# Third PSUM pair set and third one-hot set; every table chunk now split into its three bf16 parts by VectorE and ScalarE, with the TensorE subtraction path removed

A Trainium2 kernel in raw Bass, reviewed for correctness before it was run.

## The reference

~~~python
import numpy as np
import jax
import jax.numpy as jnp
def _softmax(x, axis=-1):
    return jax.nn.softmax(x, axis=axis)
def _gelu(x):
    return jax.nn.gelu(x, approximate=True)
def _silu(x):
    return jax.nn.silu(x)
def _sigmoid(x):
    return jax.nn.sigmoid(x)
def _layernorm(x, axis=-1, eps=1e-05):
    m = jnp.mean(x, axis=axis, keepdims=True)
    v = jnp.var(x, axis=axis, keepdims=True)
    return (x - m) / jnp.sqrt(v + eps)
def _scatter_add(tgt, idx, src, axis=0):
    return tgt.at[idx].add(src)
def _segment_sum(src, seg, n):
    return jax.ops.segment_sum(src, seg, n)
kernel_name = 'mk_rec_standalone_d1_rec_r8_12985b'
def setup_inputs(seed: int=0):
    np.random.seed(seed)
    _w = jnp.asarray
    def _rec_inputs():
        import jax
        import jax.numpy as jnp
        _rk = jax.random.key(seed)
        r_ids = jax.random.randint(jax.random.fold_in(_rk, 1), (512, 32, 20), 0, 12500, jnp.int32)
        r_lengths = jax.random.randint(jax.random.fold_in(_rk, 2), (512, 32), 0, 21, jnp.int32)
        return (r_ids, r_lengths)
    r_ids, r_lengths = _rec_inputs()
    def _L0_rec_setup():
        import jax, jax.numpy as jnp
        import numpy as np
        B, F, V, L, E = (512, 32, 12500, 20, 64)
        key = jax.random.key(seed)
        k1, k2, k3 = jax.random.split(key, 3)
        ids = jax.random.randint(k1, (B, F, L), 0, V, dtype=jnp.int64)
        lengths = jax.random.randint(k2, (B, F), 0, L + 1, dtype=jnp.int64)
        tables = jax.random.normal(k3, (F, V, E), dtype=jnp.float32) * 0.02
        return {'ids': ids, 'lengths': lengths, 'tables': tables}
    _L0_rec_all = _L0_rec_setup()
    _L0_rec_in = {k: v for k, v in _L0_rec_all.items() if k in ('tables',)}
    del _L0_rec_all
    return {'r_ids': r_ids, 'r_lengths': r_lengths, 'L0_rec_tables': _L0_rec_in['tables']}
def reference(r_ids, r_lengths, L0_rec_tables):
    import jax
    import jax.numpy as jnp
    def _L0_rec_ref(ids, lengths, tables):
        import jax, jax.numpy as jnp
        import numpy as np
        B, F, V, L, E = (512, 32, 12500, 20, 64)
        F_, V_, E_ = tables.shape
        Bq, _, L_ = ids.shape
        flat = tables.reshape(F_ * V_, E_)
        offs = jnp.arange(F_, dtype=ids.dtype)[None, :, None] * V_
        emb = flat[ids + offs]
        mask = (jnp.arange(L_) < lengths[..., None]).astype(emb.dtype)
        pooled = jnp.einsum('bfle,bfl->bfe', emb, mask)
        out = pooled.reshape(Bq, F_ * E_)
        return jnp.nan_to_num(out)
    y = _L0_rec_ref(r_ids, r_lengths, L0_rec_tables)
    return y
_drawn_inputs = setup_inputs
def setup_inputs(seed=0):
    import zlib
    import numpy as np
    out = dict(_drawn_inputs(seed))
    spreads = {}
    factors = {}
    for name, (base, spread) in spreads.items():
        noise = np.random.default_rng([zlib.crc32(name.encode()), seed]).standard_normal(out[name].shape)
        drawn = base * np.exp(spread * noise) if base else spread * noise
        out[name] = jnp.asarray(drawn.astype(out[name].dtype))
    for name, factor in factors.items():
        out[name] = (out[name] * factor).astype(out[name].dtype)
    return out
~~~

## The kernel before

This version passed the check below.

Parts that the change does not touch are left out, as marked.

~~~python
from contextlib import ExitStack
import concourse.bass as bass
from concourse import mybir
P = 128
M = 19
TRIO = 3
GROUP = 2 * TRIO
SETS = 2
PARTS = 3
CHUNKS = 7
PER_CHUNK = 6
PAIRS = PER_CHUNK // 2
AHEAD = 2
BUFFERS = 8
SLOTS = BUFFERS // 2
PUT_AT = 2
def turn(l):
    return l % 2
PARTED_AT = {2: 16, 5: 28}
HIGH_AT = {0: 9, 1: 12, 2: 19, 3: 22, 4: 24, 5: 25, 6: 34}
PARTED_BY_VECTOR = {4: 0, 5: 1, 7: 3, 9: 4, 11: 6}
MIDDLE_AT = {0: 11, 1: 14, 3: 20, 4: 26, 6: 32}
BY_SCALAR = 3, 6
SQUARES_AT = {1: (0, 1), 3: (2, 3), 5: (4, 5)}, {33: (0, 1), 35: (2, 3), 36: (4, 5)}
ONEHOTS_AT = 7, 37
FIRST_GATHER = 45
PAIR_OF_TILES = 27
PER_BODY = 109
# ... lines 29 to 32 left out
READ_FIRST, READ_SECOND, CLEAN = 1, CHUNKS + 1, CHUNKS + 3
SKIP = 1 << 22
DMA_SCRATCH = 15 * 1024
FMAX = 3.4028234663852886e38
MAGIC = 12582912.0
BYTE_UNIT = 2.0 ** -6
UPPER = 256.0
ALU = mybir.AluOpType
ACT = mybir.ActivationFunctionType
# ... lines 42 to 48 left out
AX_X = mybir.AxisListType.X
def geometry(B, V):
    J = -(-V // P)
    HALF = B // 2
    return J, HALF, 1 + CHUNKS * PER_CHUNK
def build_embedding_bag(nc, ids, lengths, tables, lookup_ids, lookup_lengths, lookup_place, ramps, triangle,
                        out_counted, out_gathered):
    B, F, L = ids.shape
    _, V, E = tables.shape
    J, HALF, GROUPS = geometry(B, V)
    G = F - M
    BLOCKS = B // P
    TILES = BLOCKS * G
    RANKS = TILES * P
    RECORD = L + 1
    WIDE = J * TRIO
    ROOM = -(-WIDE // 4) * 4
    JC = J // CHUNKS
    CE = JC * E
    HALVES = M * 2
    N = HALVES * GROUPS
    P_COLUMNS = GROUPS + 1
    LAST = GROUPS - 1
    EVICTIONS = 1 + CHUNKS * PAIRS
    LAST_BAGS = HALF - LAST * GROUP
    LAST_WORDS = LAST_BAGS // 2
    BODIES = -(-TILES // BUFFERS)
    COLUMNS = BODIES * BUFFERS
    LAST_BODY = TILES - (BODIES - 1) * BUFFERS
    STAGES = 2 * CHUNKS
    assert LAST_BODY in (SLOTS, BUFFERS) and BUFFERS % 2 == 0 and BODIES > 1
    assert sorted(HIGH_AT) == sorted(HIGH_AT, key=HIGH_AT.get) == list(range(CHUNKS))
    assert J % CHUNKS == 0 and GROUPS * GROUP >= HALF and PER_CHUNK % 2 == 0 and CHUNKS * PER_CHUNK == LAST
    assert STAGES % AHEAD == 0 and P_COLUMNS % 2 == 0 and L < 32 and LAST_BAGS == 4 and 2 * EVICTIONS % SETS == 0
    assert L % 4 == 0 and TRIO * L <= 64 and WIDE <= 512 and HALF == 2 * P and 2 * PARTS * E <= 512
    assert (M - 1) * V + J * P <= F * V and F * V + SKIP < 1 << 24
    table_rows = tables.rearrange("f v e -> (f v) e")
    sorted_records = nc.dram_tensor("sorted_records", (RANKS, RECORD), I32, kind="Internal").ap()
    counted_bags = out_counted.rearrange("(h b) n -> h b n", h=2)
    counted_rows = counted_bags[:, 0:LAST * GROUP].rearrange("h (g x s) n -> g s h x n", x=2, s=TRIO)
    STORES = 2 * TRIO + LAST_WORDS
    added_at = {divmod(add_stage(t), STAGES): t for t in range(TILES)}
    assert add_stage(TILES - 1) < M * STAGES
    LEFT = TILES
    with ExitStack() as ctx:
        def sb(name, shape, dt):
            return ctx.enter_context(nc.sbuf_tensor(name, shape, dt))
        def psum(name, shape, dt):
            return ctx.enter_context(nc.psum_tensor(name, shape, dt))
        def sem(name):
            return ctx.enter_context(nc.semaphore(name))
        count_words = [sb(f"counts{h}", [P, J * HALF // 4], I32) for h in range(2)]
        words = [w[:].bitcast(I16).rearrange("p (j w) -> p j w", w=HALF // 2) for w in count_words]
        counts = [w[:].bitcast(F8).rearrange("p (j w x) -> p j w x", w=HALF // 2, x=2) for w in count_words]
        table = sb("table", [P, J * E], F32)
        parts = sb("parts", [P, J, PARTS, E], BF16)
        remains = sb("remains", [P, 2, CE], F32)
        onehot_p = sb("onehot_p", [P, AHEAD, PAIRS + 1, P, 2], BF16)
        onehot_j = sb("onehot_j", [P, AHEAD, PER_CHUNK + 1, ROOM], BF16)
        ramp = sb("ramp", [P, 2 * P + ROOM], F16)
        place = sb("place", [P, 2], F32)
        worth = sb("worth", [P, 2], F16)
        weights = sb("weights", [P, 2], F32)
        minus_j = sb("minus_j", [P, HALVES, PER_CHUNK], F32)
        squares = sb("squares", [P, PER_CHUNK, ROOM], BF16)
        back_a_slot = sb("back_a_slot", [P, 1], F32)
        lane = sb("lane", [P, 1], I32)
        minus_eye = sb("minus_eye", [P, P], BF16)
        p_of = sb("p_of", [P, HALVES, P_COLUMNS], F16)
        j_of = sb("j_of", [P, N], F16)
        pooled = sb("pooled", [P, BLOCKS * E], F32)
        pooled_rows = pooled[:].rearrange("p (h x e) -> p h x e", h=2, x=2)
        row_now = sb("row_now", [P, BUFFERS, RECORD], I32)
        rows = sb("rows", [P, BUFFERS, L * E], F32)
        zeros = sb("zeros", [P, L * E], F32)
        records = sb("records", [P, TILES, RECORD], I32)
        gathered = sb("gathered", [P, BUFFERS * E], F32)
        place_now = sb("place_now", [P, BUFFERS], I32)
# ... lines 127 to 131 left out
        FIRST_HALVES = slice(0, 2)
        OTHER_HALVES = slice(2, HALVES)
# ... lines 134 to 159 left out
        runs_f = until[:, 4 * COLUMNS:(4 + L // 4) * COLUMNS].rearrange("p (t q) -> p t q", t=COLUMNS)
        turn_f, arrival_f = (until[:, 2 * x * COLUMNS:2 * (x + 1) * COLUMNS].rearrange("p (x t) -> p x t", x=2)
                             for x in range(2))
        halves = piece(P + L + 1).bitcast(F16)
        tri, has_sum, before_h = halves[:, 0:2 * P], halves[:, 2 * P:2 * P + L + 1], halves[:, 2 * P + L + 1:2 * (P + L + 1)]
        pairs = [psum(f"pairs{s}", [P, 2, 512], F32) for s in range(SETS)]
        rest = psum("rest", [P, 2, 512], F32)
        sums = [psum(f"sums{h}", [P, 512], F32) for h in range(2)]
        ramps_in = sem("ramps_in")
        first_lookups_in = sem("first_lookups_in")
        other_lookups_in = sem("other_lookups_in")
        lookups_read = sem("lookups_read")
        gather_ids_in = sem("gather_ids_in")
        triangle_in = sem("triangle_in")
        iotas_done = sem("iotas_done")
        prepared = sem("prepared")
        zeros_ready = sem("zeros_ready")
        table_in = [sem(f"table_in{c}") for c in range(CHUNKS)]
        rest_done = sem("rest_done")
        cut_middle_saved = sem("cut_middle_saved")
        high_saved = sem("high_saved")
        eye_ready = sem("eye_ready")
        rest_begun = sem("rest_begun")
        chunk_copied = sem("chunk_copied")
        rest_ready = sem("rest_ready")
        middle_ready = sem("middle_ready")
        low_ready = sem("low_ready")
        low_saved = sem("low_saved")
        parts_ready = sem("parts_ready")
        table_used = sem("table_used")
        onehots_ready = sem("onehots_ready")
        minus_ready = sem("minus_ready")
        squared = sem("squared")
        scalar_onehots = sem("scalar_onehots")
        count_begun = sem("count_begun")
        counted = sem("counted")
        counts_saved = sem("counts_saved")
        products_begun = sem("products_begun")
# ... lines 198 to 218 left out
        IN_HALF = 1 + (CHUNKS - 1) * PER_CHUNK + 1
        def group(f, h, c, i):
            made = 0 if i < 0 else 1 + sum(1 if x == BY_SCALAR[h] else PER_CHUNK for x in range(c))
            return f * (2 * IN_HALF) + (h * IN_HALF + made + max(i, 0))
        def eviction(f, h, c, q):
            return f * (2 * EVICTIONS) + c * PAIRS + (h * EVICTIONS + q + 1)
        def eviction_at(stage, q):
            return eviction(stage // STAGES, stage // CHUNKS % 2, stage % CHUNKS, q)
        def slot(h, c, q):
            return (h * CHUNKS + c) * PAIRS + q
        by_vector = sorted(PARTED_BY_VECTOR.values())
        begun_in = {u: c for c, u in PARTED_AT.items()}
        high_in = {u: c for c, u in HIGH_AT.items()}
        middle_in = {u: c for c, u in MIDDLE_AT.items()}
        PARTED = len(PARTED_AT)
        def parted(f, c):
            return f * PARTED + sorted(PARTED_AT).index(c) + 1
        def whole(c):
            return table[:, c * CE:(c + 1) * CE]
        def both_halves(c):
            return whole(c).rearrange("p (x j e) -> p x j e", x=2, e=E)
        def rest_halves():
            return rest[:, :, 0:CE // 2].rearrange("p x (j e) -> p x j e", e=E)
        def part_halves(part, c):
            return parts[:, c * JC:(c + 1) * JC, part, :].rearrange("p (x j) e -> p x j e", x=2)
        def part_rows(part, c):
            return parts[:, c * JC:(c + 1) * JC, part, :]
        def table_rows_of(c):
            return whole(c).rearrange("p (j e) -> p j e", e=E)
        def remains_of(c):
            return remains[:, by_vector.index(c) % 2, :].rearrange("p (j e) -> p j e", e=E)
        def upper_half(c, x):
            uppers = whole(c).bitcast(BF16).rearrange("p (n y) -> p n y", y=2)[:, :, 1]
            return uppers[:, x * CE // 2:(x + 1) * CE // 2]
        def lookup_group(c, i):
            return LAST if i < 0 else c * PER_CHUNK + i
        def onehot_set(h, c, i):
            return h % AHEAD if i < 0 else (h * CHUNKS + c) % AHEAD
        def buffer_p(i):
            return (0, 0) if i < 0 else (1 + i // 2, i % 2)
        def pair(h, c, q):
            return pairs[(h * EVICTIONS + c * PAIRS + q + 1) % SETS]
        def sorted_tile(t):
            return TILES - 1 - t // 2 if t % 2 == 0 else t // 2
        def column(t):
            return t % BUFFERS * BODIES + t // BUFFERS
# ... lines 265 to 268 left out
        def _(sp):
            first, other = columns(FIRST_HALVES), columns(OTHER_HALVES)
            sp.dma_start(place[:], lookup_place).then_inc(ramps_in, 16)
            sp.dma_start(look_id[:, first], lookup_ids[:, first]).then_inc(first_lookups_in, 16)
            sp.dma_start(look_len[:, first], lookup_lengths[:, first]).then_inc(first_lookups_in, 16)
            sp.dma_start(ramp[:, 0:2 * P + WIDE], ramps).then_inc(ramps_in, 16)
            def load(f, c):
                src = table_rows[f * V:f * V + J * P, :].rearrange("(p j) e -> p (j e)", j=J)
                sp.dma_start(whole(c), src[:, c * CE:(c + 1) * CE]).then_inc(table_in[c], 16)
            def reload(f, c):
                if c < CHUNKS - 1:
                    sp.wait_ge(table_used, (f - 1) * (CHUNKS - 1) + c + 1)
                else:
                    sp.wait_ge(sums_done, 2 * f)
# ... lines 283 to 325 left out
        def _(pool):
# ... lines 327 to 351 left out
            def gather(b, k):
# ... lines 353 to 358 left out
                with ExitStack() as deeper:
                    for l in range(L):
                        if l > 1:
                            deeper.enter_context(pool.If(n > l))
                        if l % 2 == 0:
                            pool.wait_ge(counted, start + since(l))
                            pool.sem_inc(fill_begun, 1)
                        nc.gpsimd.indirect_dma_start(
                            out=rows[:, k, l * E:(l + 1) * E], out_offset=None, in_=table_rows,
                            in_offset=bass.IndirectOffsetOnAxis(ap=row_now[:, k, l:l + 1], axis=0),
                            bounds_check=last_row, oob_is_err=False).then_inc(rows_in[k][turn(l)], 16)
            def put(b, x):
                pool.wait_ge(gathered_ready, b * 2 + (x + 1))
# ... lines 372 to 392 left out
        def _(act):
            act.dma_start(len_tile.rearrange("p (k f) -> p k f", k=BLOCKS),
                          lengths[:, M:F].rearrange("(k p) f -> p k f", p=P)).then_inc(lengths_in, 16)
            act.dma_start(tri, triangle).then_inc(triangle_in, 16)
            act.dma_start(id_tile, ids[:, M:F, :].rearrange("(k p) f l -> p k (f l)", p=P)).then_inc(gather_ids_in, 16)
            def save_counts(f, h, c, q):
                act.wait_ge(counted, eviction(f, h, c, q) + 1)
                if q < 0:
                    dst = words[h][:, :, LAST * TRIO:LAST * TRIO + LAST_WORDS]
                    src = pair(h, c, q)[:, 0, 0:WIDE].rearrange("p (j b) -> p j b", b=TRIO)[:, :, 0:LAST_WORDS]
                else:
                    g = lookup_group(c, 2 * q)
                    dst = words[h][:, :, g * TRIO:(g + 2) * TRIO].rearrange("p j (t b) -> p j t b", t=2)
                    src = pair(h, c, q)[:, :, 0:WIDE].rearrange("p t (j b) -> p j t b", b=TRIO)
                nc.scalar.activation(dst, src, ACT.Copy).then_inc(counts_saved, 1)
            def copy_chunk(f, c):
                if f == 0 and c == min(PARTED_AT):
                    act.wait_ge(rest_begun, 1)
                elif parted(f, c) > 1:
                    act.wait_ge(low_saved, parted(f, c) - 1)
                act.wait_ge(table_in[c], f * 16 + 16)
                nc.scalar.activation(rest_halves(), both_halves(c), ACT.Copy).then_inc(chunk_copied, 1)
            def save_high(f, c):
                act.wait_ge(table_in[c], f * 16 + 16)
                uppers = whole(c).bitcast(I16).rearrange("p (j e y) -> p j e y", e=E, y=2)[:, :, :, 1]
                nc.scalar.activation(part_rows(0, c).bitcast(I16), uppers, ACT.Copy).then_inc(high_saved, 1)
            def save_middle(f, c):
                act.wait_ge(rest_ready, parted(f, c))
                nc.scalar.activation(part_halves(1, c), rest_halves(), ACT.Copy).then_inc(middle_ready, 1)
            def save_low(f, c):
                act.wait_ge(low_ready, parted(f, c))
                nc.scalar.activation(part_halves(2, c), rest_halves(), ACT.Copy).then_inc(low_saved, 1)
            def save_cut_middle(f, c):
                act.wait_ge(rest_done, f * len(by_vector) + by_vector.index(c) + 1)
                nc.scalar.activation(part_rows(1, c), remains_of(c), ACT.Copy).then_inc(cut_middle_saved, 1)
            def square(f, h, i):
                made = nc.scalar.activation(squares[:, i, :], ramp[:, 2 * P:], ACT.Square, bias=minus_j[:, 2 * f + h, i:i + 1])
                if i == PER_CHUNK - 1:
                    made.then_inc(squared, 1)
            def scalar_chunk(f, h):
                s = onehot_set(h, BY_SCALAR[h], 0)
                act.wait_ge(squared, f * 2 + (h + 1))
                nc.scalar.activation(onehot_j[:, s, 1:, :], squares[:], ACT.Relu, bias=weights[:, 0:1],
                                     scale=weights[:, 1:2]).then_inc(scalar_onehots, 1)
            for f in range(M):
                if f < 2:
                    act.wait_ge(minus_ready, 2 * f + 2)
                for h in range(2):
                    save_counts(f, h, 0, -1)
                    for c in range(CHUNKS):
                        for q in range(PAIRS):
                            save_counts(f, h, c, q)
                            u = slot(h, c, q)
                            if u - 2 in begun_in:
                                save_low(f, begun_in[u - 2])
                            if u - 1 in begun_in:
                                save_middle(f, begun_in[u - 1])
                            if u in begun_in:
                                copy_chunk(f, begun_in[u])
                            if u == ONEHOTS_AT[h]:
                                scalar_chunk(f, h)
                            for i in SQUARES_AT[h].get(u, ()):
                                square(f, h, i)
                            if u in high_in:
                                save_high(f, high_in[u])
# ... lines 458 to 460 left out
        def _(pe):
            def count(f, h, c, q):
                n = eviction(f, h, c, q)
                free = n - (SETS - 2 if h == 0 and c == 0 and q < 1 else SETS - 1)
                if not known(free, 1):
                    pe.wait_ge(counts_saved, free)
                for x in range(1 if q < 0 else 2):
                    i = -1 if q < 0 else 2 * q + x
                    if i < 0 or c != BY_SCALAR[h]:
                        pe.wait_ge(onehots_ready, group(f, h, c, i) + 1)
                    elif i == 0:
                        pe.wait_ge(onehots_ready, group(f, h, c, i) + 1)
                        pe.wait_ge(scalar_onehots, f * 2 + (h + 1))
                        pe.sem_inc(count_begun, 1)
                    s = onehot_set(h, c, i)
                    k, side = buffer_p(i)
                    last = nc.tensor.matmul(pair(h, c, q)[:, x, 0:WIDE], onehot_p[:, s, k, :, side],
                                            onehot_j[:, s, i + 1, 0:WIDE], start=True, stop=True)
                last.then_inc(counted, 1)
            def multiply(h, j0, j1):
                for j in range(j0, j1):
                    for k in range(HALF // P):
                        last = nc.tensor.matmul(sums[h][:, k * PARTS * E:(k + 1) * PARTS * E],
                                                counts[h][:, j, :, k], parts[:, j].rearrange("p t e -> p (t e)"),
                                                start=(j == 0 and k == 0), stop=(j == J - 1), skip_group_check=True)
                if j1 == J:
                    last.then_inc(sums_done, 1)
                elif h == 1 and j1 % JC == 0:
                    last.then_inc(table_used, 1)
            def begin_rest():
                pe.wait_ge(eye_ready, 1)
                pe.wait_ge(ramps_in, 32)
                for x in range(2):
                    last = nc.tensor.matmul(rest[:, x, :], minus_eye[:], ramp[:, 0:512], start=True, stop=True)
                last.then_inc(rest_begun, 1)
            def take_away(part, c, done):
                for x in range(2):
                    taken = part_halves(1, c)[:, x] if part else upper_half(c, x)
                    last = nc.tensor.matmul(rest[:, x, 0:CE // 2], minus_eye[:], taken,
                                            start=False, stop=True, skip_group_check=True)
                last.then_inc(done, 1)
            def part_table(f, u):
                if u - 2 in begun_in:
                    pe.wait_ge(middle_ready, parted(f, begun_in[u - 2]))
                    take_away(1, begun_in[u - 2], low_ready)
                if u - 1 in begun_in:
                    pe.wait_ge(chunk_copied, parted(f, begun_in[u - 1]))
                    take_away(0, begun_in[u - 1], rest_ready)
            def phase(f, h, with_counts=True, with_products=True):
                if with_counts:
                    count(f, h, 0, -1)
                if with_products:
                    pe.wait_ge(counts_saved, eviction(f, h, 0, -1))
                    free = 2 * f + (h - 1)
                    if not known(free, 1):
                        pe.wait_ge(sums_read, free)
                    pe.sem_inc(products_begun, 1)
                for c in range(CHUNKS):
                    for q in range(PAIRS):
                        if with_counts:
                            count(f, h, c, q)
                        if with_products:
                            if h == 1 and q == 0:
                                pe.wait_ge(high_saved, f * CHUNKS + (c + 1))
                                if c in PARTED_AT:
                                    pe.wait_ge(low_saved, parted(f, c))
                                else:
                                    pe.wait_ge(parts_ready, f * (CHUNKS - PARTED) + by_vector.index(c) + 1)
                                pe.sem_inc(products_begun, 1)
                            multiply(1 - h, c * JC + q * JC // PAIRS, c * JC + (q + 1) * JC // PAIRS)
                        if with_counts:
                            part_table(f, slot(h, c, q))
            def rank_lengths():
                pe.wait_ge(triangle_in, 16)
                pe.wait_ge(length_counts, 1)
                nc.tensor.matmul(sums[0][:, 0:L + 1], tri[:, 0:P], has_sum, start=True, stop=False)
                nc.tensor.matmul(sums[0][:, 0:L + 1], tri[:, P:2 * P], before_h, start=False, stop=True)
                nc.tensor.matmul(sums[1][:, 0:L + 1], tri[:, P:2 * P], before_h, start=True, stop=True).then_inc(ranked, 1)
            rank_lengths()
            begin_rest()
            phase(0, 0, with_products=False)
            phase(0, 1)
            with pe.Fori(1, M) as f:
                for h in range(2):
                    phase(f, h)
            phase(M, 0, with_counts=False)
        @block.vector
        def _(dve):
            done = [0]
            def step(ins):
                done[0] += 1
                ins.then_inc(prepared, 1)
                dve.wait_ge(prepared, done[0])
            def rows_of_block(k):
                idx = records[:, k * G:(k + 1) * G, 0:L]
                lens = len_tile[:, k * G:(k + 1) * G].unsqueeze(2).to_broadcast([P, G, L])
                if k:
                    dve.wait_ge(records_ready, k)
                nc.vector.tensor_tensor(masked, position, lens, ALU.is_ge)
                step(nc.vector.tensor_tensor(idx, id_tile[:, k, :].rearrange("p (f l) -> p f l", l=L), first_row, ALU.add))
                nc.vector.scalar_tensor_tensor(out=idx, in0=masked, scalar=float(SKIP), in1=idx,
                                               op0=ALU.mult, op1=ALU.add).then_inc(records_ready, 1)
            def by_value(x):
                return x.rearrange("p (v t) -> p v t", t=TILES)
# ... lines 565 to 576 left out
            def rank_bags():
                dve.wait_ge(ranked, 1)
                step(nc.vector.scalar_tensor_tensor(out=shift, in0=sums[0][:, 0:L + 1], scalar=-1.0, in1=before,
                                                    op0=ALU.add, op1=ALU.subtract))
# ... lines 581 to 586 left out
            def find_depths():
# ... lines 588 to 599 left out
                for k in range(BUFFERS):
                    mine = slice(column(k), column(k) + BODIES)
                    for x in range(2):
                        nc.vector.tensor_tensor_scan(arrival_f[:, x, mine], turn_f[:, x, mine], turn_f[:, x, mine], 0.0,
                                                     ALU.add, ALU.max).then_inc(scanned, 1)
                dve.wait_ge(scanned, 2 * BUFFERS)
                step(nc.vector.tensor_scalar(arrival[:], arrival_f, 16.0, None, ALU.mult))
                dve.sem_inc(depths_ready, 1)
            def columns_of_lookups(halves):
# ... lines 609 to 620 left out
                for h in range(2):
                    c = BY_SCALAR[h]
                    these = slice(halves.start + h, halves.stop, 2)
                    of_half = j_of[:].rearrange("p (h g) -> p h g", g=GROUPS)[:, these, c * PER_CHUNK:(c + 1) * PER_CHUNK]
                    nc.vector.tensor_scalar(minus_j[:, these, :], of_half, -1.0, None, ALU.mult).then_inc(minus_ready, 1)
            def weigh_lookups():
                moved = 2 * L - 0.5
                nc.vector.tensor_scalar(worth[:, 0:1], lane[:], 63.5, UPPER - 1, ALU.is_gt, ALU.mult)
                nc.vector.tensor_scalar(worth[:, 1:2], lane[:], moved, UPPER - 1, ALU.is_gt, ALU.mult)
                step(nc.vector.tensor_scalar(back_a_slot[:], lane[:], moved, None, ALU.is_gt))
                nc.vector.scalar_tensor_tensor(out=back_a_slot[:], in0=lane[:], scalar=63.5, in1=back_a_slot[:],
                                               op0=ALU.is_gt, op1=ALU.subtract)
                step(nc.vector.tensor_scalar(worth[:], worth[:], 1.0, None, ALU.add))
                nc.vector.tensor_copy(weights[:, 0:1], worth[:, 0:1])
                nc.vector.tensor_scalar(weights[:, 1:2], worth[:, 0:1], -1.0, None, ALU.mult)
            def negate_eye():
                dve.wait_ge(ramps_in, 32)
                nc.vector.tensor_scalar(minus_eye[:], ramp_twice[:, :, 0], lane[:], -1.0, ALU.is_equal,
                                        ALU.mult).then_inc(eye_ready, 1)
            def prepare(c):
                if c == 0:
                    rank_bags()
                    dve.wait_ge(gather_ids_in, 16)
                if c < BLOCKS:
                    rows_of_block(c)
                elif c == BLOCKS:
                    find_depths()
                elif c == BLOCKS + 1:
                    dve.wait_ge(other_lookups_in, 32)
                    columns_of_lookups(OTHER_HALVES)
                    dve.sem_inc(lookups_read, 1)
            ramp_twice = ramp[:, 0:2 * P].rearrange("p (n x) -> p n x", x=2)
            def single(f, h):
                if f:
                    dve.wait_ge(counted, eviction(f - 1, h, 0, -1) + 1)
                n = (2 * f + h) * GROUPS + LAST
                s = onehot_set(h, 0, -1)
                nc.vector.tensor_scalar(onehot_p[:, s, 0, :, 0], ramp_twice[:, :, 0], p_of[:, 2 * f + h, LAST:LAST + 1], None,
                                        ALU.is_equal)
                nc.vector.tensor_scalar(onehot_j[:, s, 0, :], ramp[:, 2 * P:], j_of[:, n:n + 1], worth[:, 1:2],
                                        ALU.is_equal, ALU.mult).then_inc(onehots_ready, 1)
            def onehots(f, h, c, i):
                n = (2 * f + h) * GROUPS + lookup_group(c, i)
                s = onehot_set(h, c, i)
                if i == 0:
                    stage = f * STAGES + h * CHUNKS + c
                    if stage >= AHEAD:
                        dve.wait_ge(counted, eviction_at(stage - AHEAD, PAIRS - 1) + 1)
                    of_chunk = p_of[:, 2 * f + h, c * PER_CHUNK:(c + 1) * PER_CHUNK].rearrange("p (k x) -> p k x", x=2)
                    made = nc.vector.tensor_tensor(onehot_p[:, s, 1:, :, :],
                                                   ramp_twice.unsqueeze(1).to_broadcast([P, PAIRS, P, 2]),
                                                   of_chunk.unsqueeze(2).to_broadcast([P, PAIRS, P, 2]), ALU.is_equal)
                    if c == BY_SCALAR[h]:
                        made.then_inc(onehots_ready, 1)
                if c == BY_SCALAR[h]:
                    return
                nc.vector.tensor_scalar(onehot_j[:, s, i + 1, :], ramp[:, 2 * P:], j_of[:, n:n + 1], worth[:, 0:1],
                                        ALU.is_equal, ALU.mult).then_inc(onehots_ready, 1)
            def cut_rest(f, c):
                dve.wait_ge(table_in[c], f * 16 + 16)
                uppers = whole(c).bitcast(BF16).rearrange("p (j e y) -> p j e y", e=E, y=2)[:, :, :, 1]
                nc.vector.tensor_tensor(remains_of(c), table_rows_of(c), uppers, ALU.subtract).then_inc(rest_done, 1)
            def cut_low(f, c):
                dve.wait_ge(cut_middle_saved, f * len(by_vector) + by_vector.index(c) + 1)
                nc.vector.tensor_tensor(part_rows(2, c), remains_of(c), part_rows(1, c),
                                        ALU.subtract).then_inc(parts_ready, 1)
            cleaned = [0]
            def nan_to_num(x):
                w = x.shape[1]
                cleaned[0] += 2
                nc.vector.tensor_tensor(is_nan[:, 0:w], x, x, ALU.not_equal).then_inc(clean_step, 1)
                nc.vector.tensor_scalar(x, x, FMAX, -FMAX, ALU.min, ALU.max).then_inc(clean_step, 1)
                dve.wait_ge(clean_step, cleaned[0])
                return nc.vector.copy_predicated(x, is_nan[:, 0:w], zeros[:, 0:1].to_broadcast([P, w]))
            def read_sums(f, h):
                dve.wait_ge(sums_done, 2 * f + h + 1)
                if h == 0 and f:
                    dve.wait_ge(pooled_stored, f * 16 * STORES)
                nc.vector.tensor_reduce(
                    out=pooled[:, 2 * h * E:2 * (h + 1) * E].rearrange("p (k e) -> p k e", e=E),
                    in_=sums[h][:, 0:2 * PARTS * E].rearrange("p (k t e) -> p k e t", t=PARTS, e=E),
                    axis=AX_X, op=ALU.add).then_inc(sums_read, 1)
            def clean_pooled(f):
                dve.wait_ge(sums_read, 2 * f + 3)
                nc.vector.tensor_scalar(pooled[:], pooled[:], 1.0 / BYTE_UNIT, None, ALU.mult).then_inc(pooled_scaled, 1)
                dve.wait_ge(pooled_scaled, f + 1)
                nan_to_num(pooled[:]).then_inc(pooled_ready, 1)
            def add_rows(t):
                b, k = t // BUFFERS, t % BUFFERS
                if b and k % SLOTS == 0:
                    dve.wait_ge(gathered_stored[k // SLOTS], 16 * SLOTS * b)
                rows_then = [dve.value_load(arrival[0:1, x, column(t):column(t) + 1], min_val=16, max_val=16 * L * BODIES)
                             for x in range(2)]
                for x in range(2):
                    dve.wait_ge(rows_in[k][x], rows_then[x])
                half, quarter = L * E // 2, L * E // 4
                nc.vector.tensor_tensor(rows[:, k, 0:half], rows[:, k, 0:half], rows[:, k, half:], ALU.add).then_inc(
                    halved, 1)
                dve.wait_ge(halved, 2 * t + 1)
                nc.vector.tensor_tensor(rows[:, k, 0:quarter], rows[:, k, 0:quarter], rows[:, k, quarter:half],
                                        ALU.add).then_inc(halved, 1)
                dve.wait_ge(halved, 2 * t + 2)
                nc.vector.tensor_reduce(out=gathered[:, k * E:(k + 1) * E],
                                        in_=rows[:, k, 0:quarter].rearrange("p (l e) -> p e l", e=E),
                                        axis=AX_X, op=ALU.add)
                nc.vector.tensor_copy(place_now[:, k:k + 1], row_now[:, k, L:L + 1]).then_inc(added, 1)
                if (t + 1) % SLOTS == 0:
                    dve.wait_ge(added, t + 1)
                    x = k // SLOTS
                    nan_to_num(gathered[:, x * SLOTS * E:(x + 1) * SLOTS * E]).then_inc(gathered_ready, 1)
            def chunk(f, h, c):
                stage = h * CHUNKS + c
                if c == 0:
                    single(f, h)
                for i in range(PER_CHUNK):
                    onehots(f, h, c, i)
                    if stage in PARTED_BY_VECTOR and i == 1:
                        cut_rest(f, PARTED_BY_VECTOR[stage])
                    if stage - 1 in PARTED_BY_VECTOR and i == 4:
                        cut_low(f, PARTED_BY_VECTOR[stage - 1])
                if f and stage == READ_FIRST:
                    read_sums(f - 1, 0)
                if f and stage == READ_SECOND:
                    read_sums(f - 1, 1)
                if f and stage == CLEAN:
                    clean_pooled(f - 1)
                if (f, stage) in added_at:
                    add_rows(added_at[f, stage])
            nc.vector.memset(ramp[:, 2 * P + WIDE:], 0.0)
            nc.vector.memset(zeros[:], 0.0).then_inc(zeros_ready, 1)
            dve.sem_inc(sums_read, 1)
            dve.wait_ge(iotas_done, 5 + BUFFERS)
            weigh_lookups()
            dve.wait_ge(lengths_in, 16)
            count_lengths()
            negate_eye()
            dve.wait_ge(first_lookups_in, 32)
            columns_of_lookups(FIRST_HALVES)
            for f in range(M):
                for h in range(2):
                    for c in range(CHUNKS):
                        chunk(f, h, c)
                        if f == 0 and h == 0:
                            prepare(c)
            for t in range(LEFT, TILES):
# ... lines 766 to 769 left out
def kernel(r_ids, r_lengths, L0_rec_tables):
# ... lines 771 to 774 left out
    B, F, L = ids.shape
    _, V, E = tables.shape
    J, HALF, GROUPS = geometry(B, V)
    TILES = B // P * (F - M)
# ... lines 779 to 790 left out
    arrays = {
# ... lines 792 to 797 left out
        "ramps": np.tile(ramps, (P, 1)),
# ... lines 799 to 801 left out
    args = [nc.dram_tensor(n, a.shape, mybir.dt.from_np(a.dtype), kind="ExternalInput").ap()
            for n, a in arrays.items()]
    args.append(nc.dram_tensor("out_counted", (B, M * E), F32, kind="ExternalOutput").ap())
    args.append(nc.dram_tensor("out_gathered", (TILES * P, E), F32, kind="ExternalOutput").ap())
# ... lines 806 to 810 left out
~~~

## The change

The change frees the two PSUM banks of `rest` and gives them to the count matmuls as a third `pairs` set. It also adds a third one-hot set, so VectorE and TensorE can run further ahead of ScalarE's evictions. The subtract-by-matmul path (`minus_eye`, `take_away`, `copy_chunk`, `save_middle`, `save_low`) goes away. All seven chunks of each table now follow one route: ScalarE saves the high part, VectorE forms the remainder in one of three `remains` slots, ScalarE rounds the middle part, and VectorE makes the low part two stages later.

~~~diff
--- before.py
+++ after.py
@@ -4,23 +4,24 @@
 P = 128
 M = 19
 TRIO = 3
 GROUP = 2 * TRIO
-SETS = 2
+SETS = 3
 PARTS = 3
 CHUNKS = 7
 PER_CHUNK = 6
 PAIRS = PER_CHUNK // 2
-AHEAD = 2
+AHEAD = 3
 BUFFERS = 8
 SLOTS = BUFFERS // 2
 PUT_AT = 2
 def turn(l):
     return l % 2
-PARTED_AT = {2: 16, 5: 28}
-HIGH_AT = {0: 9, 1: 12, 2: 19, 3: 22, 4: 24, 5: 25, 6: 34}
-PARTED_BY_VECTOR = {4: 0, 5: 1, 7: 3, 9: 4, 11: 6}
-MIDDLE_AT = {0: 11, 1: 14, 3: 20, 4: 26, 6: 32}
+CUT_AT = {4: 0, 5: 1, 6: 2, 8: 3, 9: 4, 10: 5, 11: 6}
+LOW_AT = {stage + 2: c for stage, c in CUT_AT.items()}
+HIGH_AT = {0: 9, 1: 12, 2: 16, 3: 19, 4: 22, 5: 25, 6: 28}
+MIDDLE_AT = {c: 3 * stage - 1 for stage, c in CUT_AT.items()}
+REMAINS = 3
 BY_SCALAR = 3, 6
 SQUARES_AT = {1: (0, 1), 3: (2, 3), 5: (4, 5)}, {33: (0, 1), 35: (2, 3), 36: (4, 5)}
 ONEHOTS_AT = 7, 37
 FIRST_GATHER = 45
@@ -78,9 +79,9 @@
     STAGES = 2 * CHUNKS
     assert LAST_BODY in (SLOTS, BUFFERS) and BUFFERS % 2 == 0 and BODIES > 1
     assert sorted(HIGH_AT) == sorted(HIGH_AT, key=HIGH_AT.get) == list(range(CHUNKS))
     assert J % CHUNKS == 0 and GROUPS * GROUP >= HALF and PER_CHUNK % 2 == 0 and CHUNKS * PER_CHUNK == LAST
-    assert STAGES % AHEAD == 0 and P_COLUMNS % 2 == 0 and L < 32 and LAST_BAGS == 4 and 2 * EVICTIONS % SETS == 0
+    assert P_COLUMNS % 2 == 0 and L < 32 and LAST_BAGS == 4 and PAIRS == 3 and sorted(CUT_AT.values()) == list(range(CHUNKS))
     assert L % 4 == 0 and TRIO * L <= 64 and WIDE <= 512 and HALF == 2 * P and 2 * PARTS * E <= 512
     assert (M - 1) * V + J * P <= F * V and F * V + SKIP < 1 << 24
     table_rows = tables.rearrange("f v e -> (f v) e")
     sorted_records = nc.dram_tensor("sorted_records", (RANKS, RECORD), I32, kind="Internal").ap()
@@ -101,9 +102,9 @@
         words = [w[:].bitcast(I16).rearrange("p (j w) -> p j w", w=HALF // 2) for w in count_words]
         counts = [w[:].bitcast(F8).rearrange("p (j w x) -> p j w x", w=HALF // 2, x=2) for w in count_words]
         table = sb("table", [P, J * E], F32)
         parts = sb("parts", [P, J, PARTS, E], BF16)
-        remains = sb("remains", [P, 2, CE], F32)
+        remains = sb("remains", [P, REMAINS, CE], F32)
         onehot_p = sb("onehot_p", [P, AHEAD, PAIRS + 1, P, 2], BF16)
         onehot_j = sb("onehot_j", [P, AHEAD, PER_CHUNK + 1, ROOM], BF16)
         ramp = sb("ramp", [P, 2 * P + ROOM], F16)
         place = sb("place", [P, 2], F32)
@@ -112,9 +113,8 @@
         minus_j = sb("minus_j", [P, HALVES, PER_CHUNK], F32)
         squares = sb("squares", [P, PER_CHUNK, ROOM], BF16)
         back_a_slot = sb("back_a_slot", [P, 1], F32)
         lane = sb("lane", [P, 1], I32)
-        minus_eye = sb("minus_eye", [P, P], BF16)
         p_of = sb("p_of", [P, HALVES, P_COLUMNS], F16)
         j_of = sb("j_of", [P, N], F16)
         pooled = sb("pooled", [P, BLOCKS * E], F32)
         pooled_rows = pooled[:].rearrange("p (h x e) -> p h x e", h=2, x=2)
@@ -162,9 +162,8 @@
                              for x in range(2))
         halves = piece(P + L + 1).bitcast(F16)
         tri, has_sum, before_h = halves[:, 0:2 * P], halves[:, 2 * P:2 * P + L + 1], halves[:, 2 * P + L + 1:2 * (P + L + 1)]
         pairs = [psum(f"pairs{s}", [P, 2, 512], F32) for s in range(SETS)]
-        rest = psum("rest", [P, 2, 512], F32)
         sums = [psum(f"sums{h}", [P, 512], F32) for h in range(2)]
         ramps_in = sem("ramps_in")
         first_lookups_in = sem("first_lookups_in")
         other_lookups_in = sem("other_lookups_in")
@@ -177,15 +176,8 @@
         table_in = [sem(f"table_in{c}") for c in range(CHUNKS)]
         rest_done = sem("rest_done")
         cut_middle_saved = sem("cut_middle_saved")
         high_saved = sem("high_saved")
-        eye_ready = sem("eye_ready")
-        rest_begun = sem("rest_begun")
-        chunk_copied = sem("chunk_copied")
-        rest_ready = sem("rest_ready")
-        middle_ready = sem("middle_ready")
-        low_ready = sem("low_ready")
-        low_saved = sem("low_saved")
         parts_ready = sem("parts_ready")
         table_used = sem("table_used")
         onehots_ready = sem("onehots_ready")
         minus_ready = sem("minus_ready")
@@ -225,36 +217,25 @@
         def eviction_at(stage, q):
             return eviction(stage // STAGES, stage // CHUNKS % 2, stage % CHUNKS, q)
         def slot(h, c, q):
             return (h * CHUNKS + c) * PAIRS + q
-        by_vector = sorted(PARTED_BY_VECTOR.values())
-        begun_in = {u: c for c, u in PARTED_AT.items()}
         high_in = {u: c for c, u in HIGH_AT.items()}
         middle_in = {u: c for c, u in MIDDLE_AT.items()}
-        PARTED = len(PARTED_AT)
-        def parted(f, c):
-            return f * PARTED + sorted(PARTED_AT).index(c) + 1
         def whole(c):
             return table[:, c * CE:(c + 1) * CE]
-        def both_halves(c):
-            return whole(c).rearrange("p (x j e) -> p x j e", x=2, e=E)
-        def rest_halves():
-            return rest[:, :, 0:CE // 2].rearrange("p x (j e) -> p x j e", e=E)
-        def part_halves(part, c):
-            return parts[:, c * JC:(c + 1) * JC, part, :].rearrange("p (x j) e -> p x j e", x=2)
         def part_rows(part, c):
             return parts[:, c * JC:(c + 1) * JC, part, :]
         def table_rows_of(c):
             return whole(c).rearrange("p (j e) -> p j e", e=E)
         def remains_of(c):
-            return remains[:, by_vector.index(c) % 2, :].rearrange("p (j e) -> p j e", e=E)
-        def upper_half(c, x):
-            uppers = whole(c).bitcast(BF16).rearrange("p (n y) -> p n y", y=2)[:, :, 1]
-            return uppers[:, x * CE // 2:(x + 1) * CE // 2]
+            return remains[:, c % REMAINS, :].rearrange("p (j e) -> p j e", e=E)
         def lookup_group(c, i):
             return LAST if i < 0 else c * PER_CHUNK + i
         def onehot_set(h, c, i):
-            return h % AHEAD if i < 0 else (h * CHUNKS + c) % AHEAD
+            if i < 0:
+                return h
+            stage = h * CHUNKS + c
+            return stage % AHEAD if stage < STAGES - 2 else stage - (STAGES - 2)
         def buffer_p(i):
             return (0, 0) if i < 0 else (1 + i // 2, i % 2)
         def pair(h, c, q):
             return pairs[(h * EVICTIONS + c * PAIRS + q + 1) % SETS]
@@ -404,27 +385,14 @@
                     g = lookup_group(c, 2 * q)
                     dst = words[h][:, :, g * TRIO:(g + 2) * TRIO].rearrange("p j (t b) -> p j t b", t=2)
                     src = pair(h, c, q)[:, :, 0:WIDE].rearrange("p t (j b) -> p j t b", b=TRIO)
                 nc.scalar.activation(dst, src, ACT.Copy).then_inc(counts_saved, 1)
-            def copy_chunk(f, c):
-                if f == 0 and c == min(PARTED_AT):
-                    act.wait_ge(rest_begun, 1)
-                elif parted(f, c) > 1:
-                    act.wait_ge(low_saved, parted(f, c) - 1)
-                act.wait_ge(table_in[c], f * 16 + 16)
-                nc.scalar.activation(rest_halves(), both_halves(c), ACT.Copy).then_inc(chunk_copied, 1)
             def save_high(f, c):
                 act.wait_ge(table_in[c], f * 16 + 16)
                 uppers = whole(c).bitcast(I16).rearrange("p (j e y) -> p j e y", e=E, y=2)[:, :, :, 1]
                 nc.scalar.activation(part_rows(0, c).bitcast(I16), uppers, ACT.Copy).then_inc(high_saved, 1)
-            def save_middle(f, c):
-                act.wait_ge(rest_ready, parted(f, c))
-                nc.scalar.activation(part_halves(1, c), rest_halves(), ACT.Copy).then_inc(middle_ready, 1)
-            def save_low(f, c):
-                act.wait_ge(low_ready, parted(f, c))
-                nc.scalar.activation(part_halves(2, c), rest_halves(), ACT.Copy).then_inc(low_saved, 1)
             def save_cut_middle(f, c):
-                act.wait_ge(rest_done, f * len(by_vector) + by_vector.index(c) + 1)
+                act.wait_ge(rest_done, f * CHUNKS + c + 1)
                 nc.scalar.activation(part_rows(1, c), remains_of(c), ACT.Copy).then_inc(cut_middle_saved, 1)
             def square(f, h, i):
                 made = nc.scalar.activation(squares[:, i, :], ramp[:, 2 * P:], ACT.Square, bias=minus_j[:, 2 * f + h, i:i + 1])
                 if i == PER_CHUNK - 1:
@@ -442,14 +410,8 @@
                     for c in range(CHUNKS):
                         for q in range(PAIRS):
                             save_counts(f, h, c, q)
                             u = slot(h, c, q)
-                            if u - 2 in begun_in:
-                                save_low(f, begun_in[u - 2])
-                            if u - 1 in begun_in:
-                                save_middle(f, begun_in[u - 1])
-                            if u in begun_in:
-                                copy_chunk(f, begun_in[u])
                             if u == ONEHOTS_AT[h]:
                                 scalar_chunk(f, h)
                             for i in SQUARES_AT[h].get(u, ()):
                                 square(f, h, i)
@@ -486,27 +448,8 @@
                 if j1 == J:
                     last.then_inc(sums_done, 1)
                 elif h == 1 and j1 % JC == 0:
                     last.then_inc(table_used, 1)
-            def begin_rest():
-                pe.wait_ge(eye_ready, 1)
-                pe.wait_ge(ramps_in, 32)
-                for x in range(2):
-                    last = nc.tensor.matmul(rest[:, x, :], minus_eye[:], ramp[:, 0:512], start=True, stop=True)
-                last.then_inc(rest_begun, 1)
-            def take_away(part, c, done):
-                for x in range(2):
-                    taken = part_halves(1, c)[:, x] if part else upper_half(c, x)
-                    last = nc.tensor.matmul(rest[:, x, 0:CE // 2], minus_eye[:], taken,
-                                            start=False, stop=True, skip_group_check=True)
-                last.then_inc(done, 1)
-            def part_table(f, u):
-                if u - 2 in begun_in:
-                    pe.wait_ge(middle_ready, parted(f, begun_in[u - 2]))
-                    take_away(1, begun_in[u - 2], low_ready)
-                if u - 1 in begun_in:
-                    pe.wait_ge(chunk_copied, parted(f, begun_in[u - 1]))
-                    take_away(0, begun_in[u - 1], rest_ready)
             def phase(f, h, with_counts=True, with_products=True):
                 if with_counts:
                     count(f, h, 0, -1)
                 if with_products:
@@ -521,24 +464,18 @@
                             count(f, h, c, q)
                         if with_products:
                             if h == 1 and q == 0:
                                 pe.wait_ge(high_saved, f * CHUNKS + (c + 1))
-                                if c in PARTED_AT:
-                                    pe.wait_ge(low_saved, parted(f, c))
-                                else:
-                                    pe.wait_ge(parts_ready, f * (CHUNKS - PARTED) + by_vector.index(c) + 1)
+                                pe.wait_ge(parts_ready, f * CHUNKS + (c + 1))
                                 pe.sem_inc(products_begun, 1)
                             multiply(1 - h, c * JC + q * JC // PAIRS, c * JC + (q + 1) * JC // PAIRS)
-                        if with_counts:
-                            part_table(f, slot(h, c, q))
             def rank_lengths():
                 pe.wait_ge(triangle_in, 16)
                 pe.wait_ge(length_counts, 1)
                 nc.tensor.matmul(sums[0][:, 0:L + 1], tri[:, 0:P], has_sum, start=True, stop=False)
                 nc.tensor.matmul(sums[0][:, 0:L + 1], tri[:, P:2 * P], before_h, start=False, stop=True)
                 nc.tensor.matmul(sums[1][:, 0:L + 1], tri[:, P:2 * P], before_h, start=True, stop=True).then_inc(ranked, 1)
             rank_lengths()
-            begin_rest()
             phase(0, 0, with_products=False)
             phase(0, 1)
             with pe.Fori(1, M) as f:
                 for h in range(2):
@@ -632,12 +569,8 @@
                                                op0=ALU.is_gt, op1=ALU.subtract)
                 step(nc.vector.tensor_scalar(worth[:], worth[:], 1.0, None, ALU.add))
                 nc.vector.tensor_copy(weights[:, 0:1], worth[:, 0:1])
                 nc.vector.tensor_scalar(weights[:, 1:2], worth[:, 0:1], -1.0, None, ALU.mult)
-            def negate_eye():
-                dve.wait_ge(ramps_in, 32)
-                nc.vector.tensor_scalar(minus_eye[:], ramp_twice[:, :, 0], lane[:], -1.0, ALU.is_equal,
-                                        ALU.mult).then_inc(eye_ready, 1)
             def prepare(c):
                 if c == 0:
                     rank_bags()
                     dve.wait_ge(gather_ids_in, 16)
@@ -663,10 +596,11 @@
                 n = (2 * f + h) * GROUPS + lookup_group(c, i)
                 s = onehot_set(h, c, i)
                 if i == 0:
                     stage = f * STAGES + h * CHUNKS + c
-                    if stage >= AHEAD:
-                        dve.wait_ge(counted, eviction_at(stage - AHEAD, PAIRS - 1) + 1)
+                    behind = AHEAD - 1 if stage % STAGES < 2 else AHEAD
+                    if stage >= behind:
+                        dve.wait_ge(counted, eviction_at(stage - behind, PAIRS - 1) + 1)
                     of_chunk = p_of[:, 2 * f + h, c * PER_CHUNK:(c + 1) * PER_CHUNK].rearrange("p (k x) -> p k x", x=2)
                     made = nc.vector.tensor_tensor(onehot_p[:, s, 1:, :, :],
                                                    ramp_twice.unsqueeze(1).to_broadcast([P, PAIRS, P, 2]),
                                                    of_chunk.unsqueeze(2).to_broadcast([P, PAIRS, P, 2]), ALU.is_equal)
@@ -680,9 +614,9 @@
                 dve.wait_ge(table_in[c], f * 16 + 16)
                 uppers = whole(c).bitcast(BF16).rearrange("p (j e y) -> p j e y", e=E, y=2)[:, :, :, 1]
                 nc.vector.tensor_tensor(remains_of(c), table_rows_of(c), uppers, ALU.subtract).then_inc(rest_done, 1)
             def cut_low(f, c):
-                dve.wait_ge(cut_middle_saved, f * len(by_vector) + by_vector.index(c) + 1)
+                dve.wait_ge(cut_middle_saved, f * CHUNKS + c + 1)
                 nc.vector.tensor_tensor(part_rows(2, c), remains_of(c), part_rows(1, c),
                                         ALU.subtract).then_inc(parts_ready, 1)
             cleaned = [0]
             def nan_to_num(x):
@@ -733,12 +667,12 @@
                 if c == 0:
                     single(f, h)
                 for i in range(PER_CHUNK):
                     onehots(f, h, c, i)
-                    if stage in PARTED_BY_VECTOR and i == 1:
-                        cut_rest(f, PARTED_BY_VECTOR[stage])
-                    if stage - 1 in PARTED_BY_VECTOR and i == 4:
-                        cut_low(f, PARTED_BY_VECTOR[stage - 1])
+                    if stage in CUT_AT and i == 1:
+                        cut_rest(f, CUT_AT[stage])
+                    if stage in LOW_AT and i == 4:
+                        cut_low(f, LOW_AT[stage])
                 if f and stage == READ_FIRST:
                     read_sums(f - 1, 0)
                 if f and stage == READ_SECOND:
                     read_sums(f - 1, 1)
@@ -752,9 +686,9 @@
             dve.wait_ge(iotas_done, 5 + BUFFERS)
             weigh_lookups()
             dve.wait_ge(lengths_in, 16)
             count_lengths()
-            negate_eye()
+            dve.wait_ge(ramps_in, 32)
             dve.wait_ge(first_lookups_in, 32)
             columns_of_lookups(FIRST_HALVES)
             for f in range(M):
                 for h in range(2):
~~~

## The check

The check is the build for the chip, then a run in the instruction-level simulator with its race detector on. The run must end, and the outputs must be finite and agree with the reference within bounds. The ways it can end:

A. it passes
B. a data race: two accesses to the same memory (SBUF, PSUM or DRAM) that nothing orders, a PSUM bank conflict among them
C. a semaphore race: a wait that different increments can meet, or an increment or clear that is not ordered with a wait and can change what the wait sees
D. deadlock or hang: instructions wait on each other for ever, whether the build finds the cycle, the simulator stops, or the run times out
E. NaN or inf turns up in an output or on the way
F. wrong values: finite, but they differ from the reference by more than the check allows
G. a read of memory that was never written or still holds another tile's data, or an access out of bounds
H. the build refuses the kernel: no space, an operand or instruction that the hardware rules do not allow, or a check of the builder such as low-precision accumulation
I. the chip stops the program with an error

## The review, before the run

**PSUM pair sets.** Three sets of two banks plus two `sums` banks use exactly eight banks.
- `EVICTIONS` is 22, so a table has 44 evictions, and 44 % 3 = 2. The rotation therefore breaks at the table boundary: indices 41, 42, 43 use sets 2, 0, 1, then 0, 1, 2 use sets 0, 1, 2.
- Index 0 reuses the set of index 42 and index 1 that of index 43, both at distance 2. Index 2 is at distance 5, and all others are at distance 3.
- `free = n - (SETS - 2 if h == 0 and c == 0 and q < 1 else SETS - 1)` gives n-1 for the first two (evictions up to n-2 saved) and n-2 otherwise (up to n-3 saved). Both are exact.
- At the first count `free` is -1. The body of `known` is not shown, but a test for "below 1" covers it.

**One-hot sets.** `STAGES` is 14. Stages 12 and 13 use sets 0 and 1, and so do the next table's stages 0 and 1.
- `behind = AHEAD - 1 if stage % STAGES < 2 else AHEAD` waits for stages 12 and 13 there. Stage 2 shares set 2 with stage 11 and waits for stage 13.
- `single` uses set h, index 0, and waits for the same h of the previous table.
- ScalarE writes stage 3 (set 0, last used by stage 0) after slot 7, and stage 13 (set 1, last used by stage 10) after slot 37. `save_counts` has by then waited on `counted` past those users. The next VectorE writers, stage 6 and the next table's stage 1, wait for stages 3 and 13.

**`remains`.** The slot is c % 3.
- Cuts of c0 to c6 run at stages 4, 5, 6, 8, 9, 10, 11; lows at 6, 7, 8, 10, 11, 12, 13.
- Each reuse follows the old chunk's low: c3 at 8 after 6, c4 at 9 after 7, c5 at 10 after 8, c6 at 11 after 10.
- ScalarE's read is closed by `cut_middle_saved` inside `cut_low`.
- What remains is a VectorE read followed by a VectorE write, ordered by program order alone; the one-hot waits now reach back too far to cover it. `nan_to_num` already reads x and then overwrites it on the same engine without a wait, and that passed. Write-after-write and read-after-write both go through ScalarE's semaphores.

**Counts.** `rest_done`, `cut_middle_saved`, `parts_ready` and `high_saved` each rise seven times per table, in order c = 0 to 6, by one engine each. All waits read `f * CHUNKS + c + 1`.

**`parts` and `table`.** The new table's cut waits on `table_in[c]`. SP starts that load only after `table_used` (or `sums_done` for c = 6), so earlier products have finished reading. TensorE waits for `high_saved` and `parts_ready` before using chunk c, so a reload cannot overtake a reader.

**Deadlock.** ScalarE blocks at slot 3·stage-1 until VectorE reaches that stage at i = 1.
- With three sets TensorE can still count through the end of that stage, and VectorE only needs counts from two or three stages back.
- Among the tightest cases is chunk 6. VectorE makes its low part at stage 13, i = 4, after ScalarE's slot 32, which needs stage 11's cut. TensorE needs the part after stage 13's first pair. No cycle forms.
- Chunk 6's high part moves from slot 34 to 28, after its load's release at the end of stage 6. SP's and Pool's bodies are not fully shown.

**Startup.** `dve.wait_ge(ramps_in, 32)` replaces the wait inside `negate_eye`, so VectorE and, through `minus_ready`, ScalarE still see `ramp`.

**Numerics and reads.** The split is the same arithmetic five chunks already used. Every read one-hot and PSUM column is written first.

**Space.** The change adds 2048 + 4144 + 3584 - 256 = 9520 bytes per partition. The visible tensors sum to about 208,650. The Trainium skill's SBUF page gives 224 KiB; less the 15 KiB `DMA_SCRATCH` this leaves 214,016. Roughly 5 KB remains for the undisplayed tensors (`is_nan`, `arrival` and the like); the scratch `piece`s must alias a large buffer, since separately they would not have fitted before.

The place deserving least trust is this space margin, then the program-order reuse of `remains`.

Chances: A 81%, B 5%, C 1%, D 4%, E 1%, F 2%, G 1%, H 4%, I 1%.

Forecast: A

## The result

The version failed with a data race.

~~~text
RaceCondition: Single-core race (core 0)
WRITE(remains) without proper synchronization with prior op READ(remains) which is DVE instruction #126, but this WRITE is only synchronized with DVE instructions through #116.
Prior Instruction I-8027 : DVE TensorTensor wait:S[cut_middle_saved]>=1 out=[dt.bfloat16@parts_set+128:[[18816, 128], [192, 14], [1, 64]]] in=[dt.float32@remains_set:[[2688, 128], [1, 896]], dt.bfloat16@parts_set+64:[[18816, 128], [192, 14], [1, 64]]] op=AluOpType.subtract  update:S[parts_ready]++1
Current Instruction I-8046 : DVE TensorTensor wait:S[table_in3]>=16 out=[dt.float32@remains_set:[[2688, 128], [1, 896]]] in=[dt.float32@table_set+2688:[[6272, 128], [1, 896]], dt.bfloat16@table_set+5377:[[12544, 128], [2, 896]]] op=AluOpType.subtract  update:S[rest_done]++1
~~~

## The repair

A later version passed the same check. Against the failing version:

~~~diff
--- before.py
+++ after.py
@@ -605,18 +605,21 @@
                                                    ramp_twice.unsqueeze(1).to_broadcast([P, PAIRS, P, 2]),
                                                    of_chunk.unsqueeze(2).to_broadcast([P, PAIRS, P, 2]), ALU.is_equal)
                     if c == BY_SCALAR[h]:
                         made.then_inc(onehots_ready, 1)
                 if c == BY_SCALAR[h]:
                     return
                 nc.vector.tensor_scalar(onehot_j[:, s, i + 1, :], ramp[:, 2 * P:], j_of[:, n:n + 1], worth[:, 0:1],
                                         ALU.is_equal, ALU.mult).then_inc(onehots_ready, 1)
             def cut_rest(f, c):
+                held = f * CHUNKS + c - REMAINS if c >= REMAINS else (f - 1) * CHUNKS + max(range(c, CHUNKS, REMAINS))
+                if held >= 0:
+                    dve.wait_ge(parts_ready, held + 1)
                 dve.wait_ge(table_in[c], f * 16 + 16)
                 uppers = whole(c).bitcast(BF16).rearrange("p (j e y) -> p j e y", e=E, y=2)[:, :, :, 1]
                 nc.vector.tensor_tensor(remains_of(c), table_rows_of(c), uppers, ALU.subtract).then_inc(rest_done, 1)
             def cut_low(f, c):
                 dve.wait_ge(cut_middle_saved, f * CHUNKS + c + 1)
                 nc.vector.tensor_tensor(part_rows(2, c), remains_of(c), part_rows(1, c),
                                         ALU.subtract).then_inc(parts_ready, 1)
             cleaned = [0]
             def nan_to_num(x):
~~~

## Why

**The two instructions.** `cut_low` for chunk c reads `remains` slot c % 3, and `cut_rest` for chunk c + 3 writes that slot again. Both run on VectorE. The message shows the first table: `cut_middle_saved>=1` is `cut_low(0, 0)` and `table_in3>=16` is `cut_rest(0, 3)`. By `CUT_AT` and `LOW_AT`, the read sits at stage 6 after i = 4 and the write at stage 8 after i = 1.

**What VectorE waits for between them.**
- At stage 7, `dve.wait_ge(counted, eviction_at(stage - behind, PAIRS - 1) + 1)` uses `behind` = 3, so it reaches stage 4.
- `cut_low(0, 1)`, also in stage 7, waits for `cut_middle_saved` of chunk 1. ScalarE raised that after `rest_done` from the cut in stage 5.
- At stage 8 the `counted` wait reaches stage 5. TensorE counts stage 5 only after its one-hots, so this proves VectorE complete through the last one-hot of stage 5.
- `cut_rest` itself waits only for the DMA in `table_in`.

No printed wait reaches the read in stage 6. Counting engine instructions only, stage 6 runs: pair one-hot, two `onehot_j`, `cut_rest(0, 2)`, three `onehot_j`, `cut_low`. If `cut_low` is #126, stage 6 begins at #119, so #116 lies before it. Which instruction #116 is depends on lines left out of `columns_of_lookups`, which `prepare(5)` runs between stages 5 and 6.

**Why the earlier version was ordered.** It waited two stages back (`AHEAD = 2`), and the low part came one stage after the cut.
- Chunk 3 was cut at stage 7. Its slot had last been read at stage 5 after i = 4, and stage 7 waited for the count of stage 5, whose last one-hot follows that read.
- Chunk 4 (cut 9, old read 6) and chunk 6 (cut 11, old read 8) were covered in the same way.

The change moved the wait to three stages back and put each reuse within a table one or two stages after the old read:

| Cut | Stage | Old read | `counted` reaches |
|---|---|---|---|
| c3 | 8 | 6 | 5 |
| c4 | 9 | 7 | 6 |
| c5 | 10 | 8 | 7 |
| c6 | 11 | 10 | 8 |

By the `counted` waits alone, all four are open in every table. From the second table on, c6 has other cover: `clean_pooled`, at the end of stage 10 and so after the old read, waits on its own `pooled_scaled`. `add_rows` has waits of that kind too, at stages that are not printed. The run reported only the first.

**The repair.** `dve.wait_ge(parts_ready, held + 1)` makes VectorE wait on the semaphore that the slot's previous `cut_low` raises on completion. For c = 3 it waits for `f * CHUNKS + 1`, and for c = 6 for `f * CHUNKS + 4`. Those are the low parts of chunks 0 and 3, since `parts_ready` rises seven times per table in chunk order. The awaited `cut_low` is always earlier in VectorE's own code, so the wait cannot lock up.

This adds real ordering and is not a mask. It is the only difference in the diff, and the run passed. The new PSUM rotation, the third one-hot set and the start-up wait therefore needed no correction to pass this check.

The `else` branch, for c < 3, handles reuse across tables. For f = 0 it gives a negative `held` and is skipped. For later tables the `counted` wait at stages 4 to 6 already reaches stages 1 to 3 of the same table, which is past the old reads. Omitting that branch should therefore also pass (not run).

**Not settled.** `nan_to_num` reads x and overwrites it in the next VectorE instruction with no wait, and it passed. There the overwriting instruction also reads x and follows directly. Which of these the detector takes into account is not shown.

## On a chip

Harm on a chip looks unlikely, and no run shows any. The Trainium skill's page "VectorE: DVE Perf Modes" describes a pipeline flush after each operation, which it says is not a data-visibility fence, and reports that one intervening operation removed its measured same-engine read-after-write hazard, and the code puts at least four VectorE operations between each such read and write. That page does not measure a write after a read, so this is an inference.

## The review in hindsight

The review found the exact spot and chose another letter. It wrote that the reuse is "ordered by program order alone; the one-hot waits now reach back too far to cover it", then closed it with "`nan_to_num` already reads x and then overwrites it on the same engine without a wait, and that passed."

The assumption was that one accepted same-engine overwrite stands for all of them. The two cases differ in visible ways: in `nan_to_num` the writer also reads x and follows directly, while `cut_rest` is a pure overwrite many instructions later.

The earlier version offered a closer precedent. Each of its `remains` reuses was covered by a `counted` wait: cut at stage 7 against a read at stage 5 with `AHEAD = 2`, and likewise 9 against 6 and 11 against 8. So the passing run never tested an uncovered reuse of `remains`, and the change removed cover that had been there. A race at 5% did not fit a place the review itself ranked second for least trust.

Its table of cuts and lows, its PSUM rotation and its semaphore counts hold, and the repaired run passed with them unchanged.

## What to carry to other kernels

When a change deepens a pipeline, list every buffer that the old, shorter wait ordered by accident, and recompute how far back the new wait reaches against each reuse. A read and a later overwrite on one engine can be reported as a race even with many instructions between them. One same-engine overwrite that passed does not clear another of a different shape. Here a wait on the semaphore that the last reader already raises closed the race, and it added no cycle because that reader is earlier in the same engine's code. Check that the awaited count is the one this reader raises.
